# A change to a kernel

A Trainium2 kernel in Tile for eight cores. Each change is traced through the code before it is run; then its result is given, and at the end why.

## The inputs

From the reference program:

~~~python
kernel_name = 'mk_seq_postln_d1_jaxref_r4_3ed2c7'
~~~

The reference program's inputs, by name, type and shape, before any split over the cores:

~~~text
L0_attn_x: bfloat16 [8, 1024, 512]
L0_attn_Wq: bfloat16 [512, 512]
L0_attn_bq: bfloat16 [512]
L0_attn_Wk: bfloat16 [512, 512]
L0_attn_bk: bfloat16 [512]
L0_attn_Wv: bfloat16 [512, 512]
L0_attn_bv: bfloat16 [512]
L0_attn_Wo: bfloat16 [512, 512]
L0_attn_bo: bfloat16 [512]
L0_ffn_gate_w: bfloat16 [1408, 512]
L0_ffn_up_w: bfloat16 [1408, 512]
L0_ffn_down_w: bfloat16 [512, 1408]
L0_ffn_gate_s: bfloat16 [1408]
L0_ffn_up_s: bfloat16 [1408]
L0_ffn_down_s: bfloat16 [512]
~~~

## The kernel

This version passes the check below.

~~~python
import ml_dtypes
import numpy as np
from concourse import bass, mybir
BF = mybir.dt.bfloat16
F32 = mybir.dt.float32
ACT = mybir.ActivationFunctionType
OP = mybir.AluOpType
AX = mybir.AxisListType
P = 128
NEG = -1.0e30
def input_shard_spec():
    cores = ("core_a", "core_b", "hbm")
    return {
        "L0_attn_x": (cores, None, None),
        "L0_attn_Wv": (cores, None),
        "L0_attn_Wo": (cores, None),
        "L0_ffn_gate_w": (cores, None),
        "L0_ffn_up_w": (cores, None),
        "L0_ffn_down_w": (cores, None),
        "L0_ffn_gate_s": (cores,),
        "L0_ffn_up_s": (cores,),
        "L0_ffn_down_s": (cores,),
    }
def _consts():
    ident = np.eye(P, dtype=np.float32)
    mask_l = np.zeros((P, P), np.float32)
    mask_r = np.zeros((P, 512), np.float32)
    tok = (np.arange(P) // 16) % 2
    key = (np.arange(512) // 16) % 2
    for r in range(2):
        mask_l[r] = tok == r
        mask_r[r] = np.where(key != r, NEG, 0.0)
    bf = ml_dtypes.bfloat16
    return np.concatenate([ident, -ident], axis=1).astype(bf), np.concatenate([mask_l, mask_r], axis=1).astype(bf)
def kernel(tc, ins, outs):
    nc = tc.nc
    from contextlib import ExitStack
    x = ins["L0_attn_x"][0]
    out = outs[0]
    groups = [list(range(8))]
    NT = 8
    with ExitStack() as ctx:
        keep = ctx.enter_context(tc.sbuf_pool(name="keep", bufs=1))
        psa = ctx.enter_context(tc.psum_pool(name="psa", bufs=2))
        pss = ctx.enter_context(tc.psum_pool(name="pss", bufs=2))
        psf = ctx.enter_context(tc.psum_pool(name="psf", bufs=4))
        mid = ctx.enter_context(tc.sbuf_pool(name="mid", bufs=4))
        early_ctx = ExitStack()
        early = early_ctx.enter_context(tc.sbuf_pool(name="early", bufs=1))
        ident_np, mask_np = _consts()
        ident_t = keep.tile([P, 2 * P], BF, name="ident_t")
        nc.sync.dma_start(ident_t[:], nc.inline_tensor(ident_np, name="ident_c")[:])
        ident = ident_t[:, 0:128]
        neg_ident = ident_t[:, 128:256]
        xn = early.tile([P, 8, 512], BF, name="xn")
        xv = x.rearrange("(j p) e -> p j e", p=P)
        wn = {k: early.tile([P, 4, 512], BF, name="n_" + k) for k in "qk"}
        def load_wn(k):
            nc.sync.dma_start(out=wn[k][:], in_=ins["L0_attn_W" + k].rearrange("(j p) e -> p j e", p=P))
        for q in range(4):
            if q == 2:
                load_wn("q")
            nc.sync.dma_start(out=xn[:, 2 * q : 2 * q + 2, :], in_=xv[:, 2 * q : 2 * q + 2, :])
        sm = early.tile([48, 4, 32], BF, name="sm")
        for k, nm in enumerate(("L0_attn_bq", "L0_attn_bk", "L0_attn_bv")):
            nc.sync.dma_start(
                out=sm[16 * k : 16 * k + 16],
                in_=ins[nm][:].rearrange("(h d) -> h d", d=32).unsqueeze(1).to_broadcast([16, 4, 32]),
            )
        load_wn("k")
        von = early.tile([P, 512], BF, name="von")
        nc.sync.dma_start(out=von[0:64], in_=ins["L0_attn_Wv"][:, :])
        nc.sync.dma_start(out=von[64:128], in_=ins["L0_attn_Wo"][:, :])
        gun = early.tile([P, 3, 512], BF, name="gun")
        gus = early.tile([P, 3], BF, name="gus")
        nc.vector.memset(gun[32:64, 2, :], 0.0)
        nc.vector.memset(gus[32:64, 2:3], 0.0)
        for q, nm in enumerate(("gate", "up")):
            w, sv = ins[f"L0_ffn_{nm}_w"], ins[f"L0_ffn_{nm}_s"][:].unsqueeze(1)
            nc.sync.dma_start(out=gun[:, q, :], in_=w[0:128, :])
            nc.sync.dma_start(out=gun[64 * q : 64 * q + 48, 2, :], in_=w[128:176, :])
            nc.sync.dma_start(out=gus[:, q : q + 1], in_=sv[0:128])
            nc.sync.dma_start(out=gus[64 * q : 64 * q + 48, 2:3], in_=sv[128:176])
        dn = early.tile([64, 1408], BF, name="dn")
        nc.sync.dma_start(out=dn[:], in_=ins["L0_ffn_down_w"][:, :])
        ds = early.tile([P, 64], BF, name="ds")
        nc.sync.dma_start(out=ds[:], in_=ins["L0_ffn_down_s"][:].unsqueeze(0).to_broadcast([P, 64]))
        mask = keep.tile([P, 640], BF, name="mask")
        nc.sync.dma_start(mask[:], nc.inline_tensor(mask_np, name="mask_c")[:])
        mask_l = mask[:, 0:128]
        mask_r = mask[:, 128:640]
        bo = early.tile([P, 512], BF, name="bo")
        nc.sync.dma_start(out=bo[:], in_=ins["L0_attn_bo"][:].unsqueeze(0).to_broadcast([P, 512]))
        xr = keep.tile([P, NT, 512], BF, name="xr")
        xrows = x.rearrange("(h i r) e -> i h r e", h=16, i=8, r=8)
        for i in range(NT):
            nc.sync.dma_start(out=xr[:, i, :], in_=xrows[i])
        halfc = keep.tile([P, 1], F32, name="halfc")
        nc.vector.memset(halfc[:], -0.5)
        qbd_f = keep.tile([P, 128, 64], F32, name="qbd_f")
        vbd_f = keep.tile([P, 128, 64], F32, name="vbd_f")
        for t in (qbd_f, vbd_f):
            for half in range(2):
                nc.gpsimd.memset(t[:, 64 * half : 64 * half + 64, :], 0.0)
        qbd = qbd_f[:].bitcast(BF)
        vbd = vbd_f[:].bitcast(BF)
        flip = [0]
        def evac(dst, src):
            flip[0] += 1
            if flip[0] % 2:
                nc.vector.tensor_copy(dst, src)
            else:
                nc.scalar.copy(dst, src)
        def gather(dst, src, pattern):
            with tc.collective(replica_groups=groups, shared_outs=[dst], sems=1) as cc:
                (recv,) = cc.sems
                inc = cc.remote_dma_broadcast_einops(dst, src, remote_sem=recv, repeat=pattern)
                cc.wait_inc(recv, inc, acquire=[dst])
        xT = early.tile([P, 4, 1024], BF, name="xT")
        for q in range(4):
            pt = psf.tile([P, 4, 256], BF, name="pt", tag="f")
            for c in range(4):
                for j in range(2):
                    nc.tensor.transpose(pt[:, c, j * 128 : j * 128 + 128], xn[:, 2 * q + j, c * 128 : c * 128 + 128], ident)
            evac(xT[:, :, 256 * q : 256 * q + 256], pt[:])
        wT = {}
        for k in "qk":
            wT[k] = early.tile([P, 4, 512], BF, name="wT" + k)
            for c2 in range(2):
                pt = psf.tile([P, 2, 512], BF, name="pt", tag="f")
                for cc_ in range(2):
                    for j in range(4):
                        c = 2 * c2 + cc_
                        nc.tensor.transpose(pt[:, cc_, j * 128 : j * 128 + 128], wn[k][:, j, c * 128 : c * 128 + 128], ident)
                evac(wT[k][:, 2 * c2 : 2 * c2 + 2, :], pt[:])
        pst = psa.tile([P, 48], BF, name="pst", tag="a")
        nc.tensor.transpose(pst[:], sm[:].rearrange("p b d -> p (b d)"), ident[0:48, 0:48])
        small = keep.tile([P, 48], F32, name="small")
        nc.vector.tensor_copy(small[:], pst[:])
        vo_src = early.tile([P, 4, 128], BF, name="vo_src")
        pt = psa.tile([P, 4, 128], BF, name="pt2", tag="a")
        for c in range(4):
            nc.tensor.transpose(pt[:, c, :], von[:, c * 128 : c * 128 + 128], ident)
        nc.vector.tensor_copy(vo_src[:], pt[:])
        vo = keep.tile([P, 8, 4, 128], BF, name="vo")
        gather(vo[:], vo_src[:], "R p e c -> S p R e c")
        q_sb = early.tile([P, 256, 16], BF, name="q_sb")
        k_sb = keep.tile([P, 256, 16], BF, name="k_sb")
        v_sb = keep.tile([P, 256, 16], BF, name="v_sb")
        proj = dict(q=q_sb, k=k_sb, v=v_sb)
        def project(k, hps):
            n = "qkv".index(k)
            for hp in hps:
                ps = psf.tile([P, 2, 256], F32, name="psqkv", tag="f")
                for hh in range(2):
                    h = 2 * hp + hh
                    for c in range(4):
                        if k == "v":
                            w = vo[:, hp, c, 32 * hh : 32 * hh + 32]
                        else:
                            w = wT[k][:, c, 32 * h : 32 * h + 32]
                        for b in range(4):
                            nc.tensor.matmul(
                                ps[32 * b : 32 * b + 32, hh, :],
                                w,
                                xT[:, c, b::4],
                                start=(c == 0),
                                stop=(c == 3),
                                tile_position=(0, 32 * b),
                            )
                dst = proj[k][:, :, 2 * hp : 2 * hp + 2].rearrange("p m h -> p h m")
                if hp % 2 == 0:
                    nc.vector.tensor_tensor(
                        dst,
                        ps[:],
                        small[:, 16 * n + 2 * hp : 16 * n + 2 * hp + 2].unsqueeze(2).to_broadcast([P, 2, 256]),
                        op=OP.add,
                    )
                else:
                    for hh in range(2):
                        h = 2 * hp + hh
                        nc.scalar.activation(
                            dst[:, hh, :], ps[:, hh, :], ACT.Identity, bias=small[:, 16 * n + h : 16 * n + h + 1]
                        )
        def spread_q(eng, half):
            for b in range(4):
                pr = slice(32 * b, 32 * b + 32)
                eng.tensor_copy(
                    qbd[pr, 64 * half : 64 * half + 64, 32 * b : 32 * b + 32],
                    q_sb[pr, 128 * half : 128 * half + 128, :].rearrange("p (g m) h -> p g (m h)", m=2),
                )
        project("q", range(8))
        spread_q(nc.vector, 0)
        spread_q(nc.gpsimd, 1)
        gun2 = early.tile([P, 3, 512], BF, name="gun2")
        gusf = early.tile([P, 3], F32, name="gusf")
        nc.vector.tensor_copy(gusf[:, 0:2], gus[:, 0:2])
        nc.vector.tensor_copy(gusf[0:112, 2:3], gus[0:112, 2:3])
        for q in range(3):
            pr = P if q < 2 else 112
            nc.vector.tensor_scalar(gun2[0:pr, q, :], gun[0:pr, q, :], gusf[0:pr, q : q + 1], None, op0=OP.mult)
        gu_src = early.tile([P, 4, 2, 176], BF, name="gu_src")
        for q in range(3):
            pr = P if q < 2 else 112
            pt = psa.tile([P, 4, 128], BF, name="pt2", tag="a")
            for c in range(4):
                nc.tensor.transpose(pt[:, c, 0:pr], gun2[0:pr, q, c * 128 : c * 128 + 128], ident[0:pr, 0:pr])
            if q < 2:
                evac(gu_src[:, :, q, 0:128], pt[:])
            else:
                for g in range(2):
                    evac(gu_src[:, :, g, 128:176], pt[:, :, 64 * g : 64 * g + 48])
        gu = keep.tile([P, 4, 2, 1408], BF, name="gu")
        gather(
            gu[:].rearrange("p e g i -> p (e g) i"),
            gu_src[:].rearrange("p e g i -> p (e g) i"),
            "R p e i -> S p e (R i)",
        )
        d_src = early.tile([P, 11, 64], BF, name="d_src")
        pt = psa.tile([P, 11, 64], BF, name="pt2", tag="a")
        for c in range(11):
            nc.tensor.transpose(pt[:, c, :], dn[:, c * 128 : c * 128 + 128], ident[0:64, 0:64])
        nc.vector.tensor_tensor(d_src[:], pt[:], ds[:].unsqueeze(1).to_broadcast([P, 11, 64]), op=OP.mult)
        dT = keep.tile([P, 8, 11, 64], BF, name="dT")
        gather(
            dT[:].rearrange("p r c h -> p r (c h)"),
            d_src[:].rearrange("p c h -> p (c h)"),
            "R p f -> S p R f",
        )
        project("k", range(8))
        for i in range(NT):
            nc.gpsimd.tensor_tensor(xr[:, i, :], xr[:, i, :], bo[:], op=OP.add)
        scale = 1.0 / np.sqrt(32.0)
        sp, mxs, probs = {}, {}, {}
        def scores(i):
            m0 = 32 * i
            s = pss.tile([P, 16, 32], F32, name="s", tag="s")
            for g in range(16):
                nc.tensor.matmul(
                    s[:, g, :],
                    qbd[:, 16 * i + g, :],
                    k_sb[:, m0 + 2 * g : m0 + 2 * g + 2, :].rearrange("p m h -> p (m h)"),
                    start=(g == 0),
                    stop=False,
                )
            nc.tensor.matmul(s[:].rearrange("p g k -> p (g k)"), mask_l, mask_r, start=False, stop=True)
            mx = mid.tile([P, 16], BF, name="mx")
            nc.vector.tensor_reduce(mx[:], s[:], axis=AX.X, op=OP.max)
            sp[i], mxs[i] = s, mx
        def softmax(i):
            s = sp[i]
            nc.tensor.matmul(
                s[:],
                neg_ident,
                mxs[i][:].unsqueeze(2).to_broadcast([P, 16, 32]),
                start=False,
                stop=True,
                skip_group_check=True,
            )
            pe = mid.tile([P, 16, 32], BF, name="pe", bufs=2)
            nc.scalar.activation(pe[:], s[:], ACT.Exp, scale=float(scale))
            sums = mid.tile([P, 16], F32, name="sums")
            nc.vector.tensor_reduce(sums[:], pe[:], axis=AX.X, op=OP.add)
            rs = mid.tile([P, 16], F32, name="rs")
            nc.vector.reciprocal(rs[:], sums[:])
            pn = mid.tile([P, 16, 32], BF, name="pn", bufs=2)
            nc.gpsimd.tensor_tensor(pn[:], pe[:], rs[:].unsqueeze(2).to_broadcast([P, 16, 32]), op=OP.mult)
            pT = mid.tile([P, 16, 32], BF, name="pT")
            probs[i] = (pn, pT)
        def probs_t(i):
            pn, pT = probs[i]
            nc.vector.transpose(pT[:].rearrange("p g k -> p (g k)"), pn[:].rearrange("p g k -> p (g k)"))
        vts = [keep.tile([P, 32, 32], BF, name=f"vt{j}") for j in range(2)]
        def spread_v(quarter, engs):
            vt = vts[quarter % 2]
            m0 = 64 * quarter
            nc.vector.transpose(
                vt[:].rearrange("p g d -> p (g d)"), v_sb[:, m0 : m0 + 64, :].rearrange("p m h -> p (m h)")
            )
            for b in range(4):
                pr = slice(32 * b, 32 * b + 32)
                engs[b].tensor_copy(vbd[pr, 32 * quarter : 32 * quarter + 32, 32 * b : 32 * b + 32], vt[pr])
        scores(0)
        scores(1)
        project("v", range(0, 2))
        softmax(0)
        project("v", range(2, 4))
        softmax(1)
        probs_t(0)
        project("v", range(4, 8))
        probs_t(1)
        spread_v(0, [nc.vector] * 4)
        scores(2)
        scores(3)
        early_ctx.close()
        late = ctx.enter_context(tc.sbuf_pool(name="late", bufs=2, reuse_waits="tile"))
        ypool = ctx.enter_context(tc.sbuf_pool(name="ypool", bufs=1, reuse_waits="tile"))
        def layernorm(dst, z, tagp):
            st = late.tile([P, 6], F32, name=tagp + "st")
            nc.vector.bn_stats(st[:], z)
            mv = late.tile([P, 2], F32, name=tagp + "mv")
            nc.vector.bn_aggr(mv[:], st[:])
            ve = late.tile([P, 3], F32, name=tagp + "ve")
            nc.vector.tensor_scalar(ve[:, 0:1], mv[:, 1:2], 1e-5, None, op0=OP.add)
            nc.gpsimd.tensor_tensor(ve[:, 1:2], ve[:, 0:1], halfc[:], op=OP.pow)
            nc.vector.tensor_scalar(ve[:, 2:3], mv[:, 0:1], ve[:, 1:2], -1.0, op0=OP.mult, op1=OP.mult)
            nc.scalar.activation(dst, z, ACT.Identity, bias=ve[:, 2:3], scale=ve[:, 1:2])
        y = ypool.tile([P, NT, 512], BF, name="y")
        yT, oTs, hds = {}, {}, {}
        def values(i):
            pT = probs[i][1]
            o = pss.tile([P, 16, 32], F32, name="o", tag="s")
            for g in range(16):
                nc.tensor.matmul(o[:, g, :], vbd[:, 16 * i + g, :], pT[:, g, :], start=True, stop=True)
            oT = late.tile([P, 4, 16, 8], BF, name="oT")
            nc.scalar.copy(
                oT[:].rearrange("p a h r -> p r a h"),
                o[:].rearrange("p g k -> p (g k)").rearrange("p (r a h) -> p r a h", r=8, a=4),
            )
            oTs[i] = oT
        def wo(i):
            oT = oTs[i]
            zp = psa.tile([P, 8, 64], F32, name="zp", tag="a")
            for a in range(4):
                nc.tensor.matmul(
                    zp[:], oT[:, a].rearrange("p h r -> p (h r)"), vo[:, :, a, 64:128], start=(a == 0), stop=(a == 3)
                )
            z = late.tile([P, 512], F32, name="z")
            nc.vector.tensor_tensor(z[:], zp[:].rearrange("p r c -> p (r c)"), xr[:, i, :], op=OP.add)
            layernorm(y[:, i, :], z[:], "a")
        def y_t(i):
            pt = psa.tile([P, 4, 128], BF, name="ypt", tag="a")
            for c in range(4):
                nc.tensor.transpose(pt[:, c, :], y[:, i, c * 128 : c * 128 + 128], ident)
            yT[i] = late.tile([P, 4, 128], BF, name="yT")
            evac(yT[i][:], pt[:])
        def gate_up(i, grp):
            if grp == 0:
                hds[i] = late.tile([P, 11, 128], BF, name="hd")
            hd = hds[i]
            i0 = 4 * grp
            n = min(4, 11 - i0)
            acc = []
            for g in range(2):
                ps = psf.tile([P, 4, 128], F32, name="gup", tag="f")
                for k in range(n):
                    ic = i0 + k
                    for e in range(4):
                        nc.tensor.matmul(
                            ps[:, k, :],
                            gu[:, e, g, ic * 128 : ic * 128 + 128],
                            yT[i][:, e, :],
                            start=(e == 0),
                            stop=(e == 3),
                        )
                acc.append(ps)
            sg = late.tile([P, 4, 128], BF, name="sg")
            nc.scalar.activation(sg[:, 0:n], acc[0][:, 0:n], ACT.Silu)
            nc.vector.tensor_tensor(hd[:, i0 : i0 + n, :], acc[1][:, 0:n], sg[:, 0:n], op=OP.mult)
        def down(i):
            hd = hds[i]
            dp = psf.tile([P, 8, 64], F32, name="dp", tag="f")
            for ic in range(11):
                nc.tensor.matmul(dp[:], hd[:, ic, :], dT[:, :, ic, :], start=(ic == 0), stop=(ic == 10))
            z2 = late.tile([P, 512], F32, name="z2")
            nc.vector.tensor_tensor(z2[:], dp[:].rearrange("p r c -> p (r c)"), y[:, i, :], op=OP.add)
            fin = late.tile([P, 512], BF, name="fin")
            layernorm(fin[:], z2[:], "b")
            if i < NT - NS:
                dst = rows[i].rearrange("R (p e) -> R p e", p=P)
                inc = cc.remote_dma_broadcast_einops(dst, fin[:], remote_sem=cc.sems[i], repeat="R p f -> S R p f")
                cc.wait_inc(cc.sems[i], inc, acquire=[dst])
                nc.sync.dma_start(
                    out=out.rearrange("R (h i r) e -> i h R (r e)", h=16, i=8, r=8)[i],
                    in_=rows[i].rearrange("R (h k) -> h R k", h=16),
                )
            else:
                dst = rows[i][:]
                inc = cc.remote_dma_broadcast_einops(dst, fin[:], remote_sem=cc.sems[i], repeat="R p f -> S p R f")
                cc.wait_inc(cc.sems[i], inc, acquire=[dst])
                orow = out.rearrange("R (h i r) e -> i R h r e", h=16, i=8, r=8)[i]
                for R in range(8):
                    eng = nc.scalar if i == NT - 1 and R % 2 else nc.sync
                    eng.dma_start(out=orow[R], in_=dst[:, R, :])
        NS = 3
        dram = ctx.enter_context(tc.tile_pool(name="dram", bufs=1, space=bass.MemoryType.DRAM))
        rows = [dram.tile([8, 65536], BF, name=f"rows{i}") for i in range(NT - NS)]
        rows += [ypool.tile([P, 8, 512], BF, name=f"srow{i}") for i in range(NS)]
        with tc.collective(replica_groups=groups, shared_outs=[t[:] for t in rows], sems=NT) as cc:
            values(0)
            values(1)
            softmax(2)
            wo(0)
            softmax(3)
            wo(1)
            probs_t(2)
            probs_t(3)
            y_t(0)
            spread_v(1, [nc.vector] * 4)
            for i in range(NT):
                if i + 2 < NT:
                    values(i + 2)
                gate_up(i, 0)
                if i + 1 < NT:
                    y_t(i + 1)
                gate_up(i, 1)
                gate_up(i, 2)
                j = 4 + 2 * i
                if j < NT:
                    scores(j)
                    scores(j + 1)
                if i + 2 < NT:
                    wo(i + 2)
                if j < NT:
                    softmax(j)
                    softmax(j + 1)
                    probs_t(j)
                    probs_t(j + 1)
                down(i)
                if i < 2:
                    spread_v(2 + i, [nc.vector, nc.vector, nc.gpsimd, nc.gpsimd])
~~~

## The check

Each version is built for the chip and then run in the instruction-level simulator with its race detector on. The run must end, and the outputs must be finite and agree with the reference within bounds. A version can fail by a data race, a semaphore race, a deadlock, NaN or inf, wrong values, a read of memory that it has not written, or a refusal by the build. The simulator fills memory that was never written with NaN and refuses most reads of bytes that still belong to an earlier tile. Tile gives a tile its slot at its first write; tiles of one tag take their slots in the order in which the code first writes them, while other ready work may be reordered; a deadlock over slots is found when the kernel is built.

## Change 1, to the kernel above

~~~diff
--- before.py
+++ after.py
@@ -32,6 +32,14 @@
         mask_r[r] = np.where(key != r, NEG, 0.0)
     bf = ml_dtypes.bfloat16
     return np.concatenate([ident, -ident], axis=1).astype(bf), np.concatenate([mask_l, mask_r], axis=1).astype(bf)
+class _InOrder:
+    def __init__(self, tc, eng):
+        self._tc, self._eng = tc, eng
+    def __getattr__(self, name):
+        f = getattr(self._eng, name)
+        def issue(*args, **kwargs):
+            return self._tc.keep_in_program_order(f(*args, **kwargs))
+        return issue
 def kernel(tc, ins, outs):
     nc = tc.nc
     from contextlib import ExitStack
@@ -148,6 +156,7 @@
         k_sb = keep.tile([P, 256, 16], BF, name="k_sb")
         v_sb = keep.tile([P, 256, 16], BF, name="v_sb")
         proj = dict(q=q_sb, k=k_sb, v=v_sb)
+        pe_, dve, act, pool = (_InOrder(tc, e) for e in (nc.tensor, nc.vector, nc.scalar, nc.gpsimd))
         def project(k, hps):
             n = "qkv".index(k)
             for hp in hps:
@@ -160,7 +169,7 @@
                         else:
                             w = wT[k][:, c, 32 * h : 32 * h + 32]
                         for b in range(4):
-                            nc.tensor.matmul(
+                            pe_.matmul(
                                 ps[32 * b : 32 * b + 32, hh, :],
                                 w,
                                 xT[:, c, b::4],
@@ -170,7 +179,7 @@
                             )
                 dst = proj[k][:, :, 2 * hp : 2 * hp + 2].rearrange("p m h -> p h m")
                 if hp % 2 == 0:
-                    nc.vector.tensor_tensor(
+                    dve.tensor_tensor(
                         dst,
                         ps[:],
                         small[:, 16 * n + 2 * hp : 16 * n + 2 * hp + 2].unsqueeze(2).to_broadcast([P, 2, 256]),
@@ -179,7 +188,7 @@
                 else:
                     for hh in range(2):
                         h = 2 * hp + hh
-                        nc.scalar.activation(
+                        act.activation(
                             dst[:, hh, :], ps[:, hh, :], ACT.Identity, bias=small[:, 16 * n + h : 16 * n + h + 1]
                         )
         def spread_q(eng, half):
@@ -190,21 +199,21 @@
                     q_sb[pr, 128 * half : 128 * half + 128, :].rearrange("p (g m) h -> p g (m h)", m=2),
                 )
         project("q", range(8))
-        spread_q(nc.vector, 0)
-        spread_q(nc.gpsimd, 1)
+        spread_q(dve, 0)
+        spread_q(pool, 1)
         gun2 = early.tile([P, 3, 512], BF, name="gun2")
         gusf = early.tile([P, 3], F32, name="gusf")
-        nc.vector.tensor_copy(gusf[:, 0:2], gus[:, 0:2])
-        nc.vector.tensor_copy(gusf[0:112, 2:3], gus[0:112, 2:3])
+        dve.tensor_copy(gusf[:, 0:2], gus[:, 0:2])
+        dve.tensor_copy(gusf[0:112, 2:3], gus[0:112, 2:3])
         for q in range(3):
             pr = P if q < 2 else 112
-            nc.vector.tensor_scalar(gun2[0:pr, q, :], gun[0:pr, q, :], gusf[0:pr, q : q + 1], None, op0=OP.mult)
+            dve.tensor_scalar(gun2[0:pr, q, :], gun[0:pr, q, :], gusf[0:pr, q : q + 1], None, op0=OP.mult)
         gu_src = early.tile([P, 4, 2, 176], BF, name="gu_src")
         for q in range(3):
             pr = P if q < 2 else 112
             pt = psa.tile([P, 4, 128], BF, name="pt2", tag="a")
             for c in range(4):
-                nc.tensor.transpose(pt[:, c, 0:pr], gun2[0:pr, q, c * 128 : c * 128 + 128], ident[0:pr, 0:pr])
+                pe_.transpose(pt[:, c, 0:pr], gun2[0:pr, q, c * 128 : c * 128 + 128], ident[0:pr, 0:pr])
             if q < 2:
                 evac(gu_src[:, :, q, 0:128], pt[:])
             else:
@@ -219,8 +228,8 @@
         d_src = early.tile([P, 11, 64], BF, name="d_src")
         pt = psa.tile([P, 11, 64], BF, name="pt2", tag="a")
         for c in range(11):
-            nc.tensor.transpose(pt[:, c, :], dn[:, c * 128 : c * 128 + 128], ident[0:64, 0:64])
-        nc.vector.tensor_tensor(d_src[:], pt[:], ds[:].unsqueeze(1).to_broadcast([P, 11, 64]), op=OP.mult)
+            pe_.transpose(pt[:, c, :], dn[:, c * 128 : c * 128 + 128], ident[0:64, 0:64])
+        dve.tensor_tensor(d_src[:], pt[:], ds[:].unsqueeze(1).to_broadcast([P, 11, 64]), op=OP.mult)
         dT = keep.tile([P, 8, 11, 64], BF, name="dT")
         gather(
             dT[:].rearrange("p r c h -> p r (c h)"),
@@ -229,27 +238,31 @@
         )
         project("k", range(8))
         for i in range(NT):
-            nc.gpsimd.tensor_tensor(xr[:, i, :], xr[:, i, :], bo[:], op=OP.add)
+            pool.tensor_tensor(xr[:, i, :], xr[:, i, :], bo[:], op=OP.add)
         scale = 1.0 / np.sqrt(32.0)
-        sp, mxs, probs = {}, {}, {}
-        def scores(i):
+        NS = 3
+        dram = ctx.enter_context(tc.tile_pool(name="dram", bufs=1, space=bass.MemoryType.DRAM))
+        rows = [dram.tile([8, 65536], BF, name=f"rows{i}") for i in range(NT - NS)]
+        smx, mxs, pes, sms, rcs, pns, pTs = ({} for _ in range(7))
+        def s_mm(i):
             m0 = 32 * i
-            s = pss.tile([P, 16, 32], F32, name="s", tag="s")
+            pl, tag = (psf, "f") if i in (2, 3) else (pss, "s")
+            s = smx[i] = pl.tile([P, 16, 32], F32, name="s", tag=tag)
             for g in range(16):
-                nc.tensor.matmul(
+                pe_.matmul(
                     s[:, g, :],
                     qbd[:, 16 * i + g, :],
                     k_sb[:, m0 + 2 * g : m0 + 2 * g + 2, :].rearrange("p m h -> p (m h)"),
                     start=(g == 0),
                     stop=False,
                 )
-            nc.tensor.matmul(s[:].rearrange("p g k -> p (g k)"), mask_l, mask_r, start=False, stop=True)
-            mx = mid.tile([P, 16], BF, name="mx")
-            nc.vector.tensor_reduce(mx[:], s[:], axis=AX.X, op=OP.max)
-            sp[i], mxs[i] = s, mx
-        def softmax(i):
-            s = sp[i]
-            nc.tensor.matmul(
+            pe_.matmul(s[:].rearrange("p g k -> p (g k)"), mask_l, mask_r, start=False, stop=True)
+        def s_max(i):
+            mxs[i] = mid.tile([P, 16], BF, name="mx")
+            dve.tensor_reduce(mxs[i][:], smx[i][:], axis=AX.X, op=OP.max)
+        def s_exp(i):
+            s = smx[i]
+            pe_.matmul(
                 s[:],
                 neg_ident,
                 mxs[i][:].unsqueeze(2).to_broadcast([P, 16, 32]),
@@ -257,83 +270,106 @@
                 stop=True,
                 skip_group_check=True,
             )
-            pe = mid.tile([P, 16, 32], BF, name="pe", bufs=2)
-            nc.scalar.activation(pe[:], s[:], ACT.Exp, scale=float(scale))
-            sums = mid.tile([P, 16], F32, name="sums")
-            nc.vector.tensor_reduce(sums[:], pe[:], axis=AX.X, op=OP.add)
+            pes[i] = mid.tile([P, 16, 32], BF, name="pe", bufs=2)
+            act.activation(pes[i][:], s[:], ACT.Exp, scale=float(scale))
+        def s_sum(i):
+            sms[i] = mid.tile([P, 16], F32, name="sums")
+            dve.tensor_reduce(sms[i][:], pes[i][:], axis=AX.X, op=OP.add)
+        def s_norm(i):
             rs = mid.tile([P, 16], F32, name="rs")
-            nc.vector.reciprocal(rs[:], sums[:])
-            pn = mid.tile([P, 16, 32], BF, name="pn", bufs=2)
-            nc.gpsimd.tensor_tensor(pn[:], pe[:], rs[:].unsqueeze(2).to_broadcast([P, 16, 32]), op=OP.mult)
-            pT = mid.tile([P, 16, 32], BF, name="pT")
-            probs[i] = (pn, pT)
-        def probs_t(i):
-            pn, pT = probs[i]
-            nc.vector.transpose(pT[:].rearrange("p g k -> p (g k)"), pn[:].rearrange("p g k -> p (g k)"))
+            dve.reciprocal(rs[:], sms[i][:])
+            pns[i] = mid.tile([P, 16, 32], BF, name="pn", bufs=2)
+            pool.tensor_tensor(pns[i][:], pes[i][:], rs[:].unsqueeze(2).to_broadcast([P, 16, 32]), op=OP.mult)
+        def s_t(i):
+            pTs[i] = mid.tile([P, 16, 32], BF, name="pT")
+            dve.transpose(pTs[i][:].rearrange("p g k -> p (g k)"), pns[i][:].rearrange("p g k -> p (g k)"))
         vts = [keep.tile([P, 32, 32], BF, name=f"vt{j}") for j in range(2)]
-        def spread_v(quarter, engs):
-            vt = vts[quarter % 2]
+        def v_t(quarter):
             m0 = 64 * quarter
-            nc.vector.transpose(
-                vt[:].rearrange("p g d -> p (g d)"), v_sb[:, m0 : m0 + 64, :].rearrange("p m h -> p (m h)")
+            dve.transpose(
+                vts[quarter % 2][:].rearrange("p g d -> p (g d)"),
+                v_sb[:, m0 : m0 + 64, :].rearrange("p m h -> p (m h)"),
             )
-            for b in range(4):
+        def v_spread(quarter, engs):
+            for b, e in enumerate(engs):
                 pr = slice(32 * b, 32 * b + 32)
-                engs[b].tensor_copy(vbd[pr, 32 * quarter : 32 * quarter + 32, 32 * b : 32 * b + 32], vt[pr])
-        scores(0)
-        scores(1)
+                dst = vbd[pr, 32 * quarter : 32 * quarter + 32, 32 * b : 32 * b + 32]
+                if e is act:
+                    act.copy(dst, vts[quarter % 2][pr])
+                else:
+                    e.tensor_copy(dst, vts[quarter % 2][pr])
+        s_mm(0)
+        s_max(0)
+        s_mm(1)
+        s_max(1)
         project("v", range(0, 2))
-        softmax(0)
+        s_exp(0)
+        s_sum(0)
+        s_norm(0)
         project("v", range(2, 4))
-        softmax(1)
-        probs_t(0)
-        project("v", range(4, 8))
-        probs_t(1)
-        spread_v(0, [nc.vector] * 4)
-        scores(2)
-        scores(3)
+        s_exp(1)
+        s_sum(1)
+        s_norm(1)
+        project("v", range(4, 6))
+        s_t(0)
+        project("v", range(6, 8))
+        s_t(1)
+        s_mm(2)
+        s_mm(3)
+        v_t(0)
+        v_spread(0, [dve, dve, act, pool])
+        s_max(2)
+        s_max(3)
         early_ctx.close()
         late = ctx.enter_context(tc.sbuf_pool(name="late", bufs=2, reuse_waits="tile"))
         ypool = ctx.enter_context(tc.sbuf_pool(name="ypool", bufs=1, reuse_waits="tile"))
-        def layernorm(dst, z, tagp):
+        rows += [ypool.tile([P, 8, 512], BF, name=f"srow{i}") for i in range(NS)]
+        y = ypool.tile([P, NT, 512], BF, name="y")
+        yT, os_, oTs, hds, zs, zps, pts, sgs, ups = ({} for _ in range(9))
+        def ln_stats(z, tagp):
             st = late.tile([P, 6], F32, name=tagp + "st")
-            nc.vector.bn_stats(st[:], z)
+            dve.bn_stats(st[:], z)
             mv = late.tile([P, 2], F32, name=tagp + "mv")
-            nc.vector.bn_aggr(mv[:], st[:])
+            dve.bn_aggr(mv[:], st[:])
             ve = late.tile([P, 3], F32, name=tagp + "ve")
-            nc.vector.tensor_scalar(ve[:, 0:1], mv[:, 1:2], 1e-5, None, op0=OP.add)
-            nc.gpsimd.tensor_tensor(ve[:, 1:2], ve[:, 0:1], halfc[:], op=OP.pow)
-            nc.vector.tensor_scalar(ve[:, 2:3], mv[:, 0:1], ve[:, 1:2], -1.0, op0=OP.mult, op1=OP.mult)
-            nc.scalar.activation(dst, z, ACT.Identity, bias=ve[:, 2:3], scale=ve[:, 1:2])
-        y = ypool.tile([P, NT, 512], BF, name="y")
-        yT, oTs, hds = {}, {}, {}
-        def values(i):
-            pT = probs[i][1]
-            o = pss.tile([P, 16, 32], F32, name="o", tag="s")
+            dve.tensor_scalar(ve[:, 0:1], mv[:, 1:2], 1e-5, None, op0=OP.add)
+            pool.tensor_tensor(ve[:, 1:2], ve[:, 0:1], halfc[:], op=OP.pow)
+            pool.tensor_scalar(ve[:, 2:3], mv[:, 0:1], ve[:, 1:2], -1.0, op0=OP.mult, op1=OP.mult)
+            return ve
+        def ln_apply(dst, z, ve):
+            act.activation(dst, z, ACT.Identity, bias=ve[:, 2:3], scale=ve[:, 1:2])
+        def av_mm(i):
+            o = os_[i] = pss.tile([P, 16, 32], F32, name="o", tag="s")
             for g in range(16):
-                nc.tensor.matmul(o[:, g, :], vbd[:, 16 * i + g, :], pT[:, g, :], start=True, stop=True)
-            oT = late.tile([P, 4, 16, 8], BF, name="oT")
-            nc.scalar.copy(
-                oT[:].rearrange("p a h r -> p r a h"),
-                o[:].rearrange("p g k -> p (g k)").rearrange("p (r a h) -> p r a h", r=8, a=4),
+                pe_.matmul(o[:, g, :], vbd[:, 16 * i + g, :], pTs[i][:, g, :], start=True, stop=True)
+        def av_ev(i):
+            oTs[i] = late.tile([P, 4, 16, 8], BF, name="oT")
+            act.copy(
+                oTs[i][:].rearrange("p a h r -> p r a h"),
+                os_[i][:].rearrange("p g k -> p (g k)").rearrange("p (r a h) -> p r a h", r=8, a=4),
             )
-            oTs[i] = oT
-        def wo(i):
-            oT = oTs[i]
-            zp = psa.tile([P, 8, 64], F32, name="zp", tag="a")
+        def wo_mm(i):
+            zp = zps[i] = psa.tile([P, 8, 64], F32, name="zp", tag="a")
             for a in range(4):
-                nc.tensor.matmul(
-                    zp[:], oT[:, a].rearrange("p h r -> p (h r)"), vo[:, :, a, 64:128], start=(a == 0), stop=(a == 3)
+                pe_.matmul(
+                    zp[:], oTs[i][:, a].rearrange("p h r -> p (h r)"), vo[:, :, a, 64:128], start=(a == 0), stop=(a == 3)
                 )
+        def z_stats(i):
             z = late.tile([P, 512], F32, name="z")
-            nc.vector.tensor_tensor(z[:], zp[:].rearrange("p r c -> p (r c)"), xr[:, i, :], op=OP.add)
-            layernorm(y[:, i, :], z[:], "a")
-        def y_t(i):
+            dve.tensor_tensor(z[:], zps[i][:].rearrange("p r c -> p (r c)"), xr[:, i, :], op=OP.add)
+            zs[i] = (z, ln_stats(z[:], "a"))
+        def z_norm(i):
+            z, ve = zs[i]
+            ln_apply(y[:, i, :], z[:], ve)
+        def y_t(i, eng):
             pt = psa.tile([P, 4, 128], BF, name="ypt", tag="a")
             for c in range(4):
-                nc.tensor.transpose(pt[:, c, :], y[:, i, c * 128 : c * 128 + 128], ident)
+                pe_.transpose(pt[:, c, :], y[:, i, c * 128 : c * 128 + 128], ident)
             yT[i] = late.tile([P, 4, 128], BF, name="yT")
-            evac(yT[i][:], pt[:])
+            if eng is act:
+                act.copy(yT[i][:], pt[:])
+            else:
+                eng.tensor_copy(yT[i][:], pt[:])
         def gate_up(i, grp):
             if grp == 0:
                 hds[i] = late.tile([P, 11, 128], BF, name="hd")
@@ -346,7 +382,7 @@
                 for k in range(n):
                     ic = i0 + k
                     for e in range(4):
-                        nc.tensor.matmul(
+                        pe_.matmul(
                             ps[:, k, :],
                             gu[:, e, g, ic * 128 : ic * 128 + 128],
                             yT[i][:, e, :],
@@ -355,17 +391,17 @@
                         )
                 acc.append(ps)
             sg = late.tile([P, 4, 128], BF, name="sg")
-            nc.scalar.activation(sg[:, 0:n], acc[0][:, 0:n], ACT.Silu)
-            nc.vector.tensor_tensor(hd[:, i0 : i0 + n, :], acc[1][:, 0:n], sg[:, 0:n], op=OP.mult)
+            act.activation(sg[:, 0:n], acc[0][:, 0:n], ACT.Silu)
+            dve.tensor_tensor(hd[:, i0 : i0 + n, :], acc[1][:, 0:n], sg[:, 0:n], op=OP.mult)
         def down(i):
             hd = hds[i]
             dp = psf.tile([P, 8, 64], F32, name="dp", tag="f")
             for ic in range(11):
-                nc.tensor.matmul(dp[:], hd[:, ic, :], dT[:, :, ic, :], start=(ic == 0), stop=(ic == 10))
+                pe_.matmul(dp[:], hd[:, ic, :], dT[:, :, ic, :], start=(ic == 0), stop=(ic == 10))
             z2 = late.tile([P, 512], F32, name="z2")
-            nc.vector.tensor_tensor(z2[:], dp[:].rearrange("p r c -> p (r c)"), y[:, i, :], op=OP.add)
+            dve.tensor_tensor(z2[:], dp[:].rearrange("p r c -> p (r c)"), y[:, i, :], op=OP.add)
             fin = late.tile([P, 512], BF, name="fin")
-            layernorm(fin[:], z2[:], "b")
+            ln_apply(fin[:], z2[:], ln_stats(z2[:], "b"))
             if i < NT - NS:
                 dst = rows[i].rearrange("R (p e) -> R p e", p=P)
                 inc = cc.remote_dma_broadcast_einops(dst, fin[:], remote_sem=cc.sems[i], repeat="R p f -> S R p f")
@@ -382,40 +418,59 @@
                 for R in range(8):
                     eng = nc.scalar if i == NT - 1 and R % 2 else nc.sync
                     eng.dma_start(out=orow[R], in_=dst[:, R, :])
-        NS = 3
-        dram = ctx.enter_context(tc.tile_pool(name="dram", bufs=1, space=bass.MemoryType.DRAM))
-        rows = [dram.tile([8, 65536], BF, name=f"rows{i}") for i in range(NT - NS)]
-        rows += [ypool.tile([P, 8, 512], BF, name=f"srow{i}") for i in range(NS)]
         with tc.collective(replica_groups=groups, shared_outs=[t[:] for t in rows], sems=NT) as cc:
-            values(0)
-            values(1)
-            softmax(2)
-            wo(0)
-            softmax(3)
-            wo(1)
-            probs_t(2)
-            probs_t(3)
-            y_t(0)
-            spread_v(1, [nc.vector] * 4)
+            av_mm(0)
+            av_mm(1)
+            av_ev(0)
+            av_ev(1)
+            s_exp(2)
+            s_exp(3)
+            wo_mm(0)
+            s_sum(2)
+            wo_mm(1)
+            z_stats(0)
+            s_norm(2)
+            s_sum(3)
+            s_norm(3)
+            z_norm(0)
+            z_stats(1)
+            y_t(0, dve)
+            z_norm(1)
+            v_t(1)
+            s_t(2)
+            s_t(3)
+            v_spread(1, [dve, dve, act, pool])
             for i in range(NT):
+                j = 4 + 2 * i
+                gate_up(i, 0)
                 if i + 2 < NT:
-                    values(i + 2)
-                gate_up(i, 0)
+                    av_mm(i + 2)
+                    av_ev(i + 2)
+                gate_up(i, 1)
                 if i + 1 < NT:
-                    y_t(i + 1)
-                gate_up(i, 1)
+                    y_t(i + 1, dve if i % 2 else act)
                 gate_up(i, 2)
-                j = 4 + 2 * i
                 if j < NT:
-                    scores(j)
-                    scores(j + 1)
+                    s_mm(j)
+                    s_max(j)
                 if i + 2 < NT:
-                    wo(i + 2)
+                    wo_mm(i + 2)
+                    z_stats(i + 2)
                 if j < NT:
-                    softmax(j)
-                    softmax(j + 1)
-                    probs_t(j)
-                    probs_t(j + 1)
+                    s_mm(j + 1)
+                    s_max(j + 1)
+                    s_exp(j)
+                    s_exp(j + 1)
+                    s_sum(j)
+                    s_norm(j)
+                    s_sum(j + 1)
+                    s_norm(j + 1)
+                if i + 2 < NT:
+                    z_norm(i + 2)
+                if i < 2:
+                    v_t(2 + i)
+                    v_spread(2 + i, [dve, dve, pool, pool])
+                if j < NT:
+                    s_t(j)
+                    s_t(j + 1)
                 down(i)
-                if i < 2:
-                    spread_v(2 + i, [nc.vector, nc.vector, nc.gpsimd, nc.gpsimd])
~~~

### Trace

**Step 1. The diff, hunk by hunk.**
- `_InOrder` wraps an engine; each result goes through `tc.keep_in_program_order`.
- `pe_, dve, act, pool` are four wrappers; `evac` and all earlier transposes stay on bare `nc.*`.
- `project`, `spread_q`, `gun2`, the `gu_src` and `d_src` transposes and the `xr` adds go through them.
- `scores`/`softmax`/`probs_t` split into `s_mm`, `s_max`, `s_exp`, `s_sum`, `s_norm`, `s_t`; s2 and s3 move to pool `psf`, tag "f".
- `spread_v` splits into `v_t` and `v_spread`; one copy of quarters 0 and 1 goes to ScalarE, another to GpSimd.
- DRAM `rows` are made before `early_ctx.close()`; `srow` is made before `y`.
- Layernorm splits; its second `tensor_scalar` moves to GpSimd.
- `values` and `wo` split; `y_t` chooses its engine; the main loop is reordered.

**Step 2. Fixed order: what could close a cycle?** With each engine fixed in code order, data dependencies point backwards in the code. A cycle needs a tile whose first write precedes, in the code, the last access of the tile in its slot. Each tag therefore needs a list.

**Step 3. Tag "s", two banks.** First writes: s0, s1, o0, o1, then trip 0: o2, s4, s5. o0 takes s0's bank, last read by `s_exp(0)`, earlier. o1 takes s1's, freed by `s_exp(1)`. o2 takes o0's, after `av_ev(0)`. s4 takes o1's, after `av_ev(1)`. s5 takes o2's, and `av_ev(2)` stands before `s_mm(j + 1)`. Trip 1: o3 takes s4's bank after `s_exp(4)`; s6 takes s5's; s7 takes o3's after `av_ev(3)`. Trip 2: o4 takes s6's and `s_exp(6)` ran in trip 1. Trips 3 to 5 hold only o tiles. Every edge points back.

**Step 4. Tag "f", four banks.** Before s2 and s3 stand v tiles 4, 5, 6, 7. s2 and s3 take the banks of 4 and 5, whose evacuations are in `project("v", range(4, 6))`. `gate_up(0, 0)` takes those of 6 and 7; `gate_up(0, 1)` takes s2's and s3's, last read by `s_exp(2)` and `s_exp(3)`, placed before the loop. `gate_up(0, 2)` takes the first pair, consumed by `act.activation` and `dve.tensor_tensor` of group 0. `down` takes one more, freed by group 1. Two tiles live per group never exceed four.

**Step 5. Tag "a", two banks.** zp0, zp1, ypt0, ypt1, zp2, ypt2, zp3. `y_t(0, dve)` follows `z_stats(0)`, which frees zp0. ypt1 needs `z_stats(1)`, before the loop. zp2 needs ypt0's copy, done in `y_t(0)`. The three gu tiles and the d tile need bare `evac` copies; these have no fixed place but depend only on earlier transposes, so they can run when needed.

**Step 6. SBUF tags.** "pe" has two slots: pe2 replaces pe0 after `s_norm(0)`; pe4 replaces pe2 after `s_norm(2)`. "pn" has two: pn2 needs `s_t(0)`, before the collective block; pn4 needs `s_t(2)`, before the loop; pn6 (trip 1) needs `s_t(4)`, at the end of trip 0. "pT" has four: pT4 needs `av_mm(0)`, pT6 needs `av_mm(2)` from trip 0. "oT" has two: oT2 needs `wo_mm(0)`; oT3 in trip 1 needs `wo_mm(1)`. "z" and "ave": z2 at `z_stats(2)` needs `z_norm(0)`. "yT": yT2 in trip 1 replaces yT0, last read by `gate_up(0, 2)`. "hd": hd2 needs `down(0)`. "fin": fin2 needs the send of fin0, issued in trip 0. No forward edge appears.

**Step 7. Are values written before they are read?** `av_mm(0)` reads pT0 and vbd groups 0 to 15; `s_t(0)` and `v_spread(0, ...)` come first, covering groups 0 to 31. `av_mm(2)` in trip 0 reads groups 32 to 47, from quarter 1 before the loop. `av_mm(4)` in trip 2 reads groups 64 to 79, from quarter 2 in trip 0; `av_mm(6)` in trip 4 reads groups 96 onward, from quarter 3 in trip 1. `s_t(4)` ends trip 0; its reader is in trip 2. y: `y_t(2)` in trip 1 follows `z_norm(2)` in trip 0; `y_t(7)` in trip 6 follows `z_norm(7)` in trip 5. `vts[0]` is rewritten by `v_t(2)` after quarter 0's copies, a tracked write-after-read.

**Step 8. Accumulation in the moved s2 and s3.** Does anything clear the bits between `s_mm(2)` and `s_exp(2)`? The Trainium skill's PSUM page says a starting matmul clears the whole bank on the quadrants it writes. s2 keeps its own bank until `s_exp(2)`, and the starts in between (s3, o0, o1) lie in other banks. Within s2 only g = 0 starts; the other groups overwrite clear columns, then the mask and the max add onto set bits. The sum is right.

**Step 9. Operand legality.** `act.copy(dst, vts[quarter % 2][pr])` is SBUF to SBUF bf16 at partitions 64 to 95. The GpSimd copy at 96 to 127 is SBUF too. `pool.tensor_scalar(ve[:, 2:3], mv[:, 0:1], ve[:, 1:2], -1.0, ...)` takes only SBUF fp32, so GpSimd's lack of PSUM is respected. It reads `ve[:, 1:2]` just written by a GpSimd pow on the same partitions, a tracked read-after-write, for which Tile adds the wait. `act.copy(yT[i][:], pt[:])` reads bf16 PSUM, allowed.

**Step 10. Pool lifetimes.** `dram` is entered while `early` is open and outlives it. It is a different memory space; SBUF nesting remains keep, mid, early, then late and ypool after the close. The printed lines do not show whether closing is checked across spaces. `srow` and `y` swap places in `ypool`; sizes are unchanged. `srow` may lie on bytes of early tiles that peers write remotely, but it is listed in `shared_outs`, and every early reader precedes the block. Where its ready signal is placed is not printed.

**Step 11. Names.** `smx`, `pes`, `sms`, `pns`, `pTs`, `os_`, `zps` are filled before use. `NS` and `rows` are set before `down`. `e is act` compares the same wrapper objects. `keep_in_program_order` has no printed body; step 2 takes it by name.

**Step 12. Weighing.** No printed line gives a forward slot edge, an unwritten read, a cleared accumulator or an illegal operand. The riskiest new access is s2 and s3 in tag "f" across the fixed TensorE order; `s_exp(2)` and `s_exp(3)` standing before `gate_up(0, ...)` close it. Residual doubt lies with the unprinted ordering helper and the remote writes into `srow`. The forecast is a pass.

Verdict before the run: it passes the check (chance of passing: 77 in 100).

### Result

The version passed the check.

## Why change 1 passed

A near version deadlocked:

~~~text
concourse.bass_interp.DeadlockException: Deadlock detected!
Tile o_1294 (needed by I-1295, InstMatmult from kernel.py::41) is waiting for a slot of tag 's' of pool 'pss' (bufs=2); all of that tag's slots are held by s_1236, s_1254.
If the tiles on a line above must be live at the same time, raise bufs= for their tag or give some of them another tag.
Core 0, ins I-1296, InstMatmult from kernel.py::41 deadlocked waiting for instruction I-1295, InstMatmult from kernel.py::41 to start in instruction I-1296
Core 0, ins I-1297, InstMatmult from kernel.py::41 deadlocked waiting for instruction I-1295, InstMatmult from kernel.py::41 to start in instruction I-1297
[cut]
~~~

From that version to this one:

~~~diff
--- before.py
+++ after.py
@@ -247,5 +247,6 @@
         def s_mm(i):
             m0 = 32 * i
-            s = smx[i] = pss.tile([P, 16, 32], F32, name="s", tag="s")
+            pl, tag = (psf, "f") if i in (2, 3) else (pss, "s")
+            s = smx[i] = pl.tile([P, 16, 32], F32, name="s", tag=tag)
             for g in range(16):
                 pe_.matmul(
~~~

The place most likely to break was the two-bank tag "s" once TensorE is kept in code order. The rule follows from the check's slot statement: with a fixed issue order, a tile's first write must not precede, in code, work of the same engine that the access freeing its slot needs.

In the near version `s = smx[i] = pss.tile([P, 16, 32], F32, name="s", tag="s")` put s2 and s3 in `pss`. Both are written before `av_mm(0)`, yet their last readers, in `s_exp(2)` and `s_exp(3)`, come after `av_mm(1)`. The message shows `o_1294` waiting while `s_1236, s_1254` hold both slots; they are s2 and s3: the numbers lie 18 apart, one tile and the 17 matmuls of `s_mm`, and only `s_mm(2)` and `s_mm(3)` stand back to back. The freeing exp needs its TensorE matmul first, and that is queued behind the waiting one.

`pl, tag = (psf, "f") if i in (2, 3) else (pss, "s")` removes this: o0 and o1 follow s0 and s1, already read by `s_exp(0)` and `s_exp(1)`. In "f", `gate_up(0, 1)` is the first to need the banks of s2 and s3, after both exps.

The original kernel had `scores(3)`, `values(0)`, `softmax(2)` in the same order and pool. Its unpinned matmuls could be reordered, which likely let `softmax(2)` go ahead.

The trace in hindsight. Steps 3 and 4 decided it: with s2 and s3 outside "s", o0 and o1 wait only for `s_exp(0)` and `s_exp(1)`, and tag "f" has no forward edge. Recounting the lists of tags "s", "f" and "a" and the vbd group ranges gives the trace's values. Two slips. In step 5 the d tile does not need a bare `evac` copy: the pinned `dve.tensor_tensor(d_src[:], pt[:], ...)` reads it, earlier in the code than zp1, so no forward edge arises. In step 7, "`s_t(4)` ends trip 0" is false; `s_t(5)` and `down(0)` follow it in that trip, and the reader in trip 2 is still later. Step 2, as step 11 says, took `keep_in_program_order` by its name; the near version's deadlock agrees with that reading. Step 10 left the pool check across spaces and the ready signal for `srow` to unprinted lines; the pass settles both for the checker, not for a chip (not run).

To carry over. When a change pins an engine to program order, list each tag's first writes in code order and check that every slot's previous tile has its last access, and the same-engine work that access needs, earlier in the code.
